# A change to a kernel

A Trainium2 kernel in raw Bass. Each change is traced through the code before it is run; then its result is given, and at the end why.

## The inputs

From the reference program:

~~~python
kernel_name = 'mk_gnn_preln_d2_gnn_r8_7c408c'
~~~

The reference program's inputs, by name, type and shape:

~~~text
x: float32 [6250, 256]
src: int32 [200000]
dst: int32 [200000]
edge_attr_64: float32 [200000, 64]
edge_type_16: int32 [200000]
edge_weight1: float32 [200000, 1]
L0_gnn_Wq: float32 [256, 256]
L0_gnn_Wk: float32 [256, 256]
L0_gnn_Wv: float32 [256, 256]
L0_gnn_W1: float32 [64, 256]
L0_gnn_b1: float32 [256]
L0_gnn_W2: float32 [256, 8]
L0_gnn_b2: float32 [8]
L0_gnn_Wo: float32 [256, 256]
L0_gnn_bo: float32 [256]
L1_gnn_weight: float32 [16, 256, 256]
L1_gnn_gate_weight: float32 [16, 256, 1]
~~~

## The kernel

This version passes the check below. Parts that the changes do not touch are left out, as marked.

~~~python
from contextlib import ExitStack
import concourse.bass as bass
from concourse import mybir
F32 = mybir.dt.float32
BF16 = mybir.dt.bfloat16
I32 = mybir.dt.int32
ALU = mybir.AluOpType
ACT = mybir.ActivationFunctionType
AX = mybir.AxisListType
P = 128
N, E, D, H, FE, RELS = 6250, 200000, 256, 8, 64, 16
HD = D // H
HD1 = HD + 1
BLOCKS = -(-N // P)
NPAD = BLOCKS * P
LAST_ROWS = N - (BLOCKS - 1) * P
GE = 2 * P
GROUPS = 16 * BLOCKS
# ... lines 19 to 21 left out
U = 4
STEPS = GROUPS + BLOCKS - 1
ITERS = STEPS // U
CHUNKS = GROUPS // U
TSTEPS = STEPS + U
TCOLS = 2 * TSTEPS
GCOLS = 2 * GROUPS
PADNODE = NPAD - 1
# ... lines 30 to 41 stand in the diff
    if isinstance(value, int) and value <= 0:
        return
    eng.wait_ge(sem, value)
def hold(eng, sem, value, passed):
    eng.wait_ge(sem, value)
    eng.sem_inc(passed, 1)
def build(nc, x, src, dst, edge_attr, edge_type, edge_weight, wq, wk, wv, w1, b1, w2, b2, wo, bo,
          rel_w, gate_w, out):
    kv_d = nc.dram_tensor("kv_d", [NPAD, KV], F32, kind="Internal").ap()
    dstrow_d = nc.dram_tensor("dstrow_d", [TSTEPS, 2 * P], BF16, kind="Internal").ap()
    pens_d = nc.dram_tensor("pens_d", [TSTEPS, PENS], BF16, kind="Internal").ap()
    line_d = nc.dram_tensor("line_d", [1, CH, LINES], F32, kind="Internal").ap()
# ... lines 54 to 59 left out
    with ExitStack() as ctx:
        def sb(name, shape, dt=F32):
            return ctx.enter_context(nc.sbuf_tensor(name, shape, dt))
# ... lines 63 to 67 left out
        t["gbase"] = t["steps"][64:65, 0:CH]
# ... lines 69 to 93 left out
    def sb(name, shape, dt=F32):
        return ctx.enter_context(nc.sbuf_tensor(name, shape, dt))
    def ps(name, shape, dt=F32):
        return ctx.enter_context(nc.psum_tensor(name, shape, dt))
    def sem(name, n=None):
        if n is None:
            sems.append(nc.alloc_semaphore(name))
            return sems[-1]
        return [sem(f"{name}{i}") for i in range(n)]
    return ctx, sb, ps, sem
B = 7
# ... lines 105 to 108 left out
def projection_tiles(nc):
    ctx, sb, ps, sem = phase(nc)
# ... lines 111 to 121 left out
    p["lines"] = sb("lines", [1, CH, LINE])
# ... lines 123 to 129 left out
    p["stored"] = sem("late_stored")
    p["pens_set"] = sem("pens_set")
    return p
def load_batch(sp, p, x, i):
    wait(sp, p["xn_ready"], B * i)
    last = isinstance(i, int) and i == BATCHES - 1
    full = B - 1 if last else B
    rows = x[bass.ds(i * (B * P), full * P), :].rearrange("(j p) d -> p j d", p=P)
    sp.dma_start(p["xin"][:, 0:3, :], rows[:, 0:3, :]).then_inc(p["x_in"], 16)
    sp.dma_start(p["xin"][:, 3:full, :], rows[:, 3:full, :]).then_inc(p["x_in"], 16)
    if last:
        sp.dma_start(p["xin"][0:LAST_ROWS, B - 1, :], x[(BLOCKS - 1) * P:N, :]).then_inc(p["x_in"], 16)
def edge_tables(nc, t, p, x, wq, wk, wv, src, dst, edge_type, edge_weight, dstrow_d, src_d, rel_d, norm_d, past_d):
    ctx, sb, ps, sem = phase(nc)
    dstrow, drow, pens, lines = p["dstrow"], p["drow"], p["pens"], p["lines"]
    J = -(-GROUPS // P)
    FULL_J = FULL_GROUPS // P
    REST = FULL_GROUPS - FULL_J * P
    PADROWS = GROUPS - FULL_J * P
    with ctx:
# ... lines 150 to 176 left out
        grpf = sb("grpf", [1, TSTEPS])
        moved = sb("moved", [1, TSTEPS])
        goes_on = sb("goes_on", [1, TSTEPS])
        whole = sb("whole", [1, TSTEPS])
        base = sb("base", [1, CH, 1])
        HS = TSTEPS // 2
# ... lines 183 to 194 left out
        link = sem("link")
# ... lines 196 to 207 left out
        stored = sem("stored")
# ... lines 209 to 223 left out
        def _(sp):
# ... lines 225 to 238 left out
            with nc.allow_non_contiguous_dma(reason="784 numbers"):
                sp.dma_start(past_d[:, 0:FULL_J * P].rearrange("a (j p) -> (a p) j", p=P), past[:, 0:FULL_J]).then_inc(stored, 16)
                sp.dma_start(past_d[:, FULL_J * P:GROUPS].rearrange("a p -> p a"), past[0:PADROWS, FULL_J:FULL_J + 1]).then_inc(stored, 16)
            load_batch(sp, p, x, 1)
            sp.wait_ge(turned_taken, 4)
            sp.dma_start(src_d, t_src[:, :]).then_inc(stored, 16)
            sp.wait_ge(turned_taken, 8)
            sp.dma_start(rel_d, t_rel[:, :]).then_inc(stored, 16)
            sp.wait_ge(turned_taken, 12)
            sp.dma_start(norm_d, t_norm[:, :]).then_inc(stored, 16)
            full = TSTEPS // P
            sp.wait_ge(turned_taken, len(jobs) - 4 + ST)
            sp.dma_start(dstrow_d[0:full * P, :].rearrange("(c p) e -> p c e", p=P),
                         dstrow[:, 0:full, :, :].rearrange("s c k p -> s c (k p)")).then_inc(p["stored"], 16)
            sp.dma_start(dstrow_d[full * P:TSTEPS, :],
                         dstrow[0:TSTEPS - full * P, full, :, :].rearrange("s k p -> s (k p)")).then_inc(p["stored"], 16)
            sp.wait_ge(stored, 16 * 5)
        @block.gpsimd
        def _(pool):
# ... lines 258 to 266 left out
            pool.iota(iota_i[:, :], [[1, TSTEPS]], base=0, channel_multiplier=0).then_inc(consts, 1)
            pool.iota(iota_g[:, :], [[P, J]], base=0, channel_multiplier=1).then_inc(consts, 1)
# ... lines 269 to 271 left out
            pool.memset(pens[:, :, :], -BIG).then_inc(p["pens_set"], 1)
        @block.tensor
        def _(pe):
            pe.wait_ge(consts, 8)
            pe.wait_ge(passed_ready, J)
            for half in range(2):
                for j in range(J):
                    rows = P if j < FULL_J else PADROWS
# ... lines 280 to 284 left out
            for n, (f, to, half, k) in enumerate(jobs):
# ... lines 286 to 293 left out
                if n < STEP_JOBS:
                    for i, (j, a, b) in enumerate(spans(half, BLOCKS - 1)):
                        rows = P if j < FULL_J else PADROWS
                        last = nc.tensor.matmul(turned[n % 4][:, a - half * HS:b - half * HS], f[0:rows, j, k::2], pick[0:rows, j, a:b],
                                                start=(i == 0), stop=(b == half * HS + HS), skip_group_check=True)
                else:
                    for j in range(4 * half, min(4 * half + 4, J)):
                        rows = P if j < FULL_J else PADROWS
# ... lines 302 to 306 left out
            def on_line(to, half, column, shift, first, last):
                parts = [(j, max(a, j * P + shift), b) for j, a, b in spans(half, BLOCKS - 1 + shift) if max(a, j * P + shift) < b]
                for i, (j, a, b) in enumerate(parts):
                    rows = P if j < FULL_J else PADROWS
                    done = nc.tensor.matmul(to[0:1, a - half * HS:b - half * HS], column[0:rows, j:j + 1], pick[0:rows, j, a - shift:b - shift],
# ... lines 312 to 318 left out
            for st in range(ST):
# ... lines 320 to 322 left out
                for j in range(max(0, a - BLOCKS + 1) // P, min(J - 1, (b - 1) // P) + 1):
                    rows = P if j < FULL_J else PADROWS
# ... lines 325 to 328 left out
        def _(act):
# ... lines 330 to 339 left out
            for st in range(ST):
                n = len(jobs) + st
                rows = min(P, TSTEPS - st * P)
                act.wait_ge(turned_ready, n + 1)
                nc.scalar.activation(drow[0:rows, st, :], turned[n % 4][0:rows, 0:GE], ACT.Copy).then_inc(drow_ready, 1)
# ... lines 345 to 347 left out
        def _(dve):
            n = [0]
            def done(ins):
                n[0] += 1
                ins.then_inc(link, 1)
                dve.wait_ge(link, n[0])
# ... lines 354 to 361 left out
            for j in range(J):
                rows = P if j < FULL_J else PADROWS
# ... lines 364 to 367 left out
            nc.vector.tensor_scalar(past[:, :], key[:, :], 1.0, None, ALU.add).then_inc(past_ready, 1)
            nc.vector.tensor_scalar(step128[:, :], iota_s[:, :], float(P), None, ALU.mult)
            nc.vector.tensor_copy(first_dst[:, :], dst_f[:, :, 0])
            nc.vector.tensor_scalar(less_last[:, :], dst_f[:, :, GE - 1], -1.0, None, ALU.mult).then_inc(columns_ready, 1)
            nc.vector.tensor_tensor(spread[:, :], dst_f[:, :, 0], dst_f[:, :, GE - 1], ALU.subtract).then_inc(columns_ready, 1)
# ... lines 373 to 384 left out
            for half in range(2):
                a, b = half * HS, half * HS + HS
                nc.vector.scalar_tensor_tensor(out=nbase[:, a:b], in0=count[half][:, 0:HS], scalar=-float(P),
                                               in1=step128[:, a:b], op0=ALU.mult, op1=ALU.add).then_inc(link, 1)
# ... lines 389 to 391 left out
            dve.wait_ge(link, n[0])
            for m, (f, to, half, k) in enumerate(jobs[0:4]):
# ... lines 394 to 396 left out
                nc.vector.tensor_tensor(view, turned[m][:, 0:HS], nbase[:, a:b], ALU.subtract).then_inc(dst_taken, 1)
            dve.wait_ge(typ_in, 16 * 3)
            dve.wait_ge(src_cast, 1)
            nc.vector.scalar_tensor_tensor(out=rel_f, in0=typ_i[:, :, :], scalar=float(NPAD), in1=src_f,
                                           op0=ALU.mult, op1=ALU.add).then_inc(rel_cast, 1)
            for half in range(2):
                a, b = half * HS, half * HS + HS
                nc.vector.tensor_copy(grpf[:, a:b], count[half][0:1, 0:HS])
                nc.vector.tensor_scalar(t["groups"][:, a:b], count[half][32:33, 0:HS], 1.0, None, ALU.add)
                c0 = -(-a // R)
                c1 = min(-(-b // R), CH)
                nc.vector.tensor_scalar(t["gbase"][:, c0:c1], count[half][64:65, R * c0 - a:HS:R][:, 0:c1 - c0], float(GROUPS - R), None, ALU.min)
                nc.vector.scalar_tensor_tensor(out=blkf[:, a:b], in0=count[half][0:1, 0:HS], scalar=-1.0, in1=iota_s[0:1, a:b],
                                               op0=ALU.mult, op1=ALU.add).then_inc(base_ready, 1)
            dve.wait_ge(base_ready, 2)
            nc.vector.tensor_copy(t["block"], blkf[:, :])
            done(nc.vector.memset(moved[:, 0:1], 0.0))
            done(nc.vector.tensor_tensor(moved[:, 1:TSTEPS], grpf[:, 1:TSTEPS], grpf[:, 0:TSTEPS - 1], ALU.subtract))
# ... lines 415 to 419 left out
            for j in range(B):
                nc.vector.tensor_scalar(p["xn"][:, j, :], p["xin"][:, j, :], p["mv"][:, j, 0:1], p["rstd"][:, j, :],
                                        ALU.subtract, ALU.mult).then_inc(p["xn_ready"], 1)
            dve.wait_ge(joint_ready, 2)
            dve.wait_ge(whole_ready, 2)
            for half in range(2):
                a, b = half * HS, half * HS + HS
                nc.vector.scalar_tensor_tensor(out=goes_on[:, a:b], in0=joint[half][0:1, 0:HS], scalar=0.0, in1=moved[:, a:b],
                                               op0=ALU.is_equal, op1=ALU.mult)
                last = nc.vector.tensor_scalar(whole[:, a:b], count[half][0:1, 0:HS], 0.0, None, ALU.is_equal)
            done(last)
# ... lines 431 to 447 stand in the diff
    with eng.Fori(0, pairs) as i:
        body(2 * i + 1, 1, i)
        body(2 * i + 2, 0, i + 1)
    if last > 2 * pairs + 1:
        body(last - 1, 1, pairs)
def node_projections(nc, t, p, q, att, x, kv_d, pens_d, line_d):
    ctx, sb, ps, sem = p["phase"]
# ... lines 455 to 457 left out
    drow, pens, lines = p["drow"], p["pens"], p["lines"]
# ... lines 459 to 462 left out
    with ctx:
# ... lines 464 to 466 left out
        kvo = sb("kvo", [P, B, KV])
# ... lines 468 to 483 left out
        def batches(eng, iteration):
            iteration(0, True)
            with eng.Fori(1, BATCHES - 1) as i:
# ... lines 487 to 489 left out
        def _(sp):
            def stores(i):
                for j in range(B):
                    n = B * i + j
                    sp.wait_ge(kv_ready, n + 1)
                    sp.dma_start(kv_d[bass.ds(n * P, P), :], kvo[:, j, :]).then_inc(kv_stored[j], 16)
            def store_lines(a, b):
# ... lines 497 to 503 stand in the diff
            sp.wait_ge(pens_ready, ST)
# ... lines 505 to 518 stand in the diff
                sp.wait_ge(kv_stored[j], 16 * BATCHES)
            sp.wait_ge(p["stored"], 16 * (2 + 2 + 2 * H + 2))
        @block.gpsimd
        def _(pool):
            pool.memset(kvo[:, :, D:KV], 1.0).then_inc(ones_set, 1)
            pool.memset(att[:, 0, :], 0.0)
        @block.vector
        def _(dve):
            def moments(i, j):
                nc.vector.bn_stats(stats[:, j, :], xin[:, j, :]).then_inc(stats_ready, 1)
            def aggregate(i, js):
                hold(dve, stats_ready, B * i + js[-1] + 1, dve_go)
# ... lines 531 to 536 left out
            def normalise(i, j):
                nc.vector.tensor_scalar(xn[:, j, :], xin[:, j, :], mv[:, j, 0:1], rstd[:, j, :],
                                        ALU.subtract, ALU.mult).then_inc(xn_ready, 1)
            def loaded(i):
                if isinstance(i, int) and i == BATCHES - 1:
                    hold(dve, x_in, 16 * (X_LOADS * BATCHES + 1), dve_go)
                else:
                    hold(dve, x_in, 16 * X_LOADS * (i + 1), dve_go)
            def q_part(part, n):
                return q[:, bass.ds(n, 1), part * D:(part + 1) * D].rearrange("p a d -> p (a d)")
            def split(i, j):
                n = B * i + j
                first = isinstance(i, int) and i == 0
                dve.wait_ge(q0_ready, n + 1)
                nc.vector.scalar_tensor_tensor(out=qr[:, j, :], in0=qq[SLOT[j]][:, 0:D], scalar=HD ** -0.5, in1=q_part(0, n),
                                               op0=ALU.mult, op1=ALU.subtract).then_inc(qr_ready, 1)
# ... lines 553 to 585 left out
            def penalties(st):
                rows = min(P, TSTEPS - st * P)
# ... lines 588 to 590 left out
                nc.vector.tensor_tensor(differs[0:rows, st % 2, 1:GE], d[:, 1:GE], d[:, 0:GE - 1], ALU.not_equal).then_inc(differs_ready, 1)
# ... lines 592 to 594 left out
                nc.vector.tensor_scalar(pens[0:rows, st, 1:GE], differs[0:rows, st % 2, 1:GE], -BIG, None, ALU.mult).then_inc(pens_ready, 1)
# ... lines 596 to 658 left out
IN_RANGE = "counted on the chip: s - BLOCKS < group(s) <= s and below GROUPS, block(s) = s - group(s)"
LOADS = 4
def block_of(nc, eng, t, s):
    return nc.values_load(t["block"][0:1, bass.ds(s, 1)], engines=(eng.engine,), min_val=0, max_val=BLOCKS - 1,
                          skip_runtime_bounds_check_because=IN_RANGE)
def load_four(nc, eng, row, s, low, high):
    _, values = nc.values_load_multi_w_load_instructions(row[:, bass.ds(s, LOADS)], engines=(eng.engine,), min_val=low, max_val=high,
                                                         skip_runtime_bounds_check_because=IN_RANGE)
    return values
# ... lines 668 to 677 stand in the diff
    with ctx:
        w1s = sb("w1s", [P, D])
        w2s = sb("w2s", [P, 2, Q32])
        b1s = sb("b1s", [P, 2])
        b2s = sb("b2s", [P, 1])
        raw = sb("ef_raw", [P, U, P])
        efT = sb("efT", [P, U, P])
        hid = sb("hid", [P, 2, U, P])
        mlp = sb("mlp", [P, P, 2])
        dsts = sb("dsts", [P, 2, U, 2 * P], BF16)
        far_node = sb("far_node", [P, 2 * P], BF16)
        pickT = sb("pickT", [P, PICKS, 2 * P], BF16)
# ... lines 690 to 696 stand in the diff
        pens = sb("pens", [RH, PENS], BF16)
        line = sb("line", [1, LINES - R])
        shift = sb("shift", [RH, R])
        less_head = sb("less_head", [RH, R, H])
        place = sb("place", [RH, R, H])
        firstmax = sb("firstmax", [1, H, R])
        fwd = sb("fwd", [RH, GE])
        top = sb("top", [RH, GE])
        lastmax = sb("lastmax", [1, H, R + 1])
        carried = sb("carried", [1, H, R + 1])
        onward = sb("onward", [1, H, R])
        before = sb("before", [1, RH])
        after = sb("after", [1, RH])
# ... lines 710 to 712 left out
        ends = sb("ends", [RH, 2])
        wgt = sb("wgt", [P, 2, 2, R, H])
        scale = sb("scale", [P, H])
        p_hid = [ps(f"p_hid{i}", [P, 512]) for i in range(2)]
        p_mlp = ps("p_mlp", [P, 512])
        p_q = [ps(f"p_q{i}", [P, 512]) for i in range(2)]
        sums = [ps(f"sums{i}", [P, 512]) for i in range(2)]
# ... lines 720 to 728 stand in the diff
        ef_in = sem("ef_in")
        ef_turned = sem("ef_turned")
        efT_ready = sem("efT_ready")
        hid_done = sem("hid_done", 2)
        hid_ready = sem("hid_ready", 2)
        mlp_done = sem("mlp_done")
        mlp_taken = sem("mlp_taken")
        mlp_stored = sem("mlp_stored")
        dsts_in = sem("dsts_in", 2)
        idx_in = sem("kv_idx_in", 2)
        emlp_in = sem("emlp_in")
        pens_in = sem("pens_in")
# ... lines 741 to 747 stand in the diff
        hot_ready = sem("hot_ready")
        q_done = sem("q_done")
        prod_done = sem("prod_done")
        dots_done = sem("dots_done")
        score_done = sem("score_done")
# ... lines 753 to 755 left out
        link = sem("line_link")
        line_done = sem("line_done")
        line_down = sem("line_down")
        ends_link = sem("ends_link")
# ... lines 760 to 765 left out
        summed = sem("summed")
        added = sem("added")
        scaled = sem("scaled")
        pool_go = sem("at_pool_go")
        dve_go = sem("at_dve_go")
        pe_go = sem("at_pe_go")
        block = ctx.enter_context(nc.Block())
# ... lines 773 to 783 stand in the diff
        def is_chunk(c):
            return not isinstance(c, int) or 0 <= c < CH
        def is_quad(m):
            return not isinstance(m, int) or 0 <= m < CHUNKS
        @block.sync
        def _(sp):
            def load_dsts(m, x):
                if not (isinstance(m, int) and m < 2):
                    sp.wait_ge(pick_ready, U * (m - 1))
                four = dstrow_d[bass.ds(U * m, U), :].rearrange("(a s) e -> a (s e)", a=1)
                sp.dma_start(dsts[:, x, :, :].rearrange("p s e -> p (s e)"), four.to_broadcast([P, 2 * P * U])).then_inc(dsts_in[x], 16)
            def load_idx(c, half):
                if not (isinstance(c, int) and c < 2):
                    sp.wait_ge(prod_done, R * (c - 1))
                sp.dma_start(idx[:, half, :], src_d[:, bass.ds(2 * R * c, 2 * R)]).then_inc(idx_in[half], 16)
            def load_ef(m):
                if not first(m):
                    sp.wait_ge(ef_turned, m)
                if isinstance(m, int) and m == CHUNKS - 1:
                    g = U * m
# ... lines 804 to 806 left out
                else:
                    sp.dma_start(raw[:, :, :], chunks[:, bass.ds(U * m, U), :]).then_inc(ef_in, 16)
            def store_mlp(m):
                sp.wait_ge(mlp_taken, m + 1)
                sp.dma_start(mlp_d[bass.ds(U * H * m, U * H), :], mlp[0:P:Q32 // H, :, :].rearrange("r p k -> r (p k)")).then_inc(mlp_stored, 16)
            def load_chunk(c, quads):
                sp.wait_ge(mlp_stored, 16 * quads)
                if not first(c):
                    sp.wait_ge(score_done, c)
                    sp.wait_ge(place_ready, c)
                g = nc.values_load(t["gbase"][:, bass.ds(c, 1)], engines=(sp.engine,), min_val=0, max_val=GROUPS - R,
                                   skip_runtime_bounds_check_because=IN_RANGE)
                sp.dma_start(emlp[:, :], mlp_d[bass.ds(H * g, RH), :]).then_inc(emlp_in, 16)
                sp.dma_start(shift[:, :], line_d[:, bass.ds(c, 1), LINES - R:LINES].rearrange("a c e -> (a c) e")
                             .to_broadcast([RH, R])).then_inc(shift_in, 16)
                if not first(c):
                    sp.wait_ge(drop_done, c)
# ... lines 824 to 838 stand in the diff
                        store_mlp(m + 1)
            load_idx(0, 0)
            load_dsts(0, 0)
            for k in range(2):
                sp.dma_start(w1s[k * FE:(k + 1) * FE, :], w1[:, :]).then_inc(w_in, 16)
            with nc.allow_non_contiguous_dma(reason="256 numbers"):
# ... lines 845 to 848 left out
                for g in range(U):
# ... lines 850 to 854 left out
            passes(sp, body)
            sp.wait_ge(mlp_stored, 16 * CHUNKS)
        @block.gpsimd
        def _(pool):
            def gather(i, u):
# ... lines 860 to 874 stand in the diff
                    s = SLOTS * i + u
                    if is_step(s):
                        gather(i, u)
                    if is_step(s - R - 4) and (u - R - 4) % R in POOLED:
                        v = u - R - 4
                        weigh(v % SLOTS, 2 * i + v // R, (v // R) % 2)
            pool.memset(w2s[:, :, :], 0.0).then_inc(w2_cleared, 1)
            pool.memset(b2s[:, :], 0.0).then_inc(w2_cleared, 1)
            pool.memset(lastmax[:, :, 0:1], -BIG).then_inc(cleared, 1)
            pool.memset(after[:, :], -BIG).then_inc(cleared, 1)
            for h in range(H):
                pool.memset(less_head[:, :, h:h + 1], -float(h)).then_inc(cleared, 1)
            passes(pool, body)
        @block.scalar
        def _(act):
            def take_ef(m):
                act.wait_ge(ef_turned, m + 1)
                nc.scalar.activation(efT[:, :, :], p_hid[0][:, :].rearrange("p (g e) -> p g e", g=U), ACT.Copy).then_inc(efT_ready, 1)
            def take_hidden(m, half):
                act.wait_ge(hid_done[half], m + 1)
                for k in range(2):
                    nc.scalar.activation(hid[:, k, :, :], p_hid[k][:, :].rearrange("p (g e) -> p g e", g=U), ACT.Relu,
                                         bias=b1s[:, half:half + 1]).then_inc(hid_ready[half], 1)
            def take_mlp(m):
                act.wait_ge(mlp_done, m + 1)
                if not first(m):
                    act.wait_ge(mlp_stored, 16 * m)
                nc.scalar.activation(mlp[:, :, :].rearrange("r p k -> r k p"),
                                     p_mlp[:, 0:2 * P].rearrange("r (k p) -> r k p", k=2),
                                     ACT.Identity, bias=b2s[:, :]).then_inc(mlp_taken, 1)
            def measure(s, x, u, n):
                if u == 0:
                    act.wait_ge(dsts_in[x], 16 * (n + 1))
                if not first(s):
                    act.wait_ge(pick_ready, s)
                nc.scalar.activation(far_node[:, :], dsts[:, x, u, :], ACT.Abs, scale=-1.0, bias=t["node"][:, 0:1]).then_inc(far_ready, 1)
            def pick(s, u):
                act.wait_ge(far_ready, s + 1)
                if not (isinstance(s, int) and s < PICKS):
# ... lines 914 to 916 left out
            def measure_dst(s):
                if not first(s):
                    act.wait_ge(hot_ready, s)
                for k in range(2):
                    nc.scalar.activation(far_dst[:, k, :], t["iota"][:, :], ACT.Abs, scale=-1.0,
                                         bias=t["dst"][:, bass.ds(2 * s + k, 1)]).then_inc(fard_ready, 1)
            def hot(s, x):
                act.wait_ge(fard_ready, 2 * s + 2)
                if not (isinstance(s, int) and s < HOTS2):
                    act.wait_ge(summed, s + 1 - HOTS2)
                nc.scalar.activation(onehot[:, x, :, :], far_dst[:, :, :], ACT.Relu, scale=-1.0,
                                     bias=t["one"][:, 0:1]).then_inc(hot_ready, 1)
            def weights(c, x):
                act.wait_ge(drop_turned, c + 1)
                if not first(c):
                    act.wait_ge(scaled, c)
                nc.scalar.activation(scale[:, :], p_scale, ACT.Exp).then_inc(scale_ready, 1)
                if not (isinstance(c, int) and c < 2):
                    act.wait_ge(weighed, len(OWN) * (c - 1))
                    act.wait_ge(pooled, len(POOLED) * (c - 1))
                nc.scalar.activation(wgt[:, x, :, :, :].rearrange("p k r h -> p k (r h)"),
                                     p_back.rearrange("p (k e) -> p k e", k=2), ACT.Exp).then_inc(wgt_ready, 1)
# ... lines 939 to 948 stand in the diff
                        if u % U < 2:
                            take_hidden(m + 1, u % U)
                        elif u % U == 2:
                            take_mlp(m + 1)
                    if u % U == 3 and is_quad(m + 2):
# ... lines 954 to 956 left out
                    if is_step(s - LATE):
                        hot(s - LATE, (u - LATE) % HOTS2)
                    if u % R == 3 and is_chunk(c):
                        weights(c, (u // R - 1) % 2)
            for s in range(3):
                measure(s, 0, s, 0)
# ... lines 963 to 971 left out
        def _(pe):
            def turn_ef(m):
                pe.wait_ge(ef_in, 16 * (m + 1) if not (isinstance(m, int) and m == CHUNKS - 1) else 16 * (CHUNKS + 1))
                for g in range(U):
# ... lines 976 to 993 left out
            def select(s, u, b):
                pe.wait_ge(pick_ready, s + 1)
                if not (isinstance(s, int) and s < 2):
                    pe.wait_ge(prod_done, s - 1)
# ... lines 998 to 1003 left out
            def score(c, x):
                pe.wait_ge(emlp_in, 16 * (c + 1))
                hold(pe, place_ready, c + 1, pe_go)
                hold(pe, dots_done, R * (c + 1), pe_go)
                if not first(c):
                    hold(pe, wgt_ready, c, pe_go)
# ... lines 1010 to 1014 left out
            def up(c):
                hold(pe, top_done, c + 1, pe_go)
                nc.tensor.transpose(p_line[:, 0:RH], top[:, 0:1], t["ident"][0:RH, 0:RH])
                nc.tensor.transpose(p_line[:, RH:2 * RH], top[:, GE - 1:GE], t["ident"][0:RH, 0:RH]).then_inc(line_up, 1)
            def down(c):
                hold(pe, line_done, c + 1, pe_go)
                nc.tensor.transpose(p_ends[:, 0:1], before[:, :], t["ident"][0:1, 0:1])
                nc.tensor.transpose(p_ends[:, 1:2], after[:, :], t["ident"][0:1, 0:1])
                nc.tensor.matmul(p_scale, first_node[:, :], fall[:, :], start=True, stop=True).then_inc(line_down, 1)
            def turn_drop(c):
                hold(pe, drop_done, c + 1, pe_go)
                for k in range(2):
                    last = nc.tensor.transpose(p_back[:, k * RH:(k + 1) * RH], fwd[:, k::2], t["ident"][0:RH, 0:RH])
                last.then_inc(drop_turned, 1)
            def add_up(s, u, c):
                pe.wait_ge(hot_ready, s + 1)
                if u % R in POOLED:
                    pe.wait_ge(pooled, len(POOLED) * c + POOLED.index(u % R) + 1)
                else:
                    pe.wait_ge(weighed, len(OWN) * c + OWN.index(u % R) + 1)
# ... lines 1035 to 1047 stand in the diff
                            ahead = load_four(nc, pe, t["block"], s if u == 0 else s + 1, 0, BLOCKS - 1)
                        select(s + 1, u + 1, ahead[(u + 1) % LOADS])
                    if is_chunk(c) and u % R < 4:
                        if u % R == 0:
                            score(c, (u // R - 1) % 2)
                        elif u % R == 1:
# ... lines 1054 to 1058 left out
                    if is_quad(m + 1):
                        if u % U == 0:
                            hidden(m + 1, 0)
                        elif u % U == 1:
                            mlp_out(m + 1, 0)
                            hidden(m + 1, 1)
                        elif u % U == 2:
                            mlp_out(m + 1, 1)
                    if u % U == 2 and is_quad(m + 2):
# ... lines 1068 to 1075 left out
            hidden(0, 1)
            mlp_out(0, 1)
            turn_ef(1)
            passes(pe, body)
        @block.vector
# ... lines 1081 to 1090 stand in the diff
                    dve.wait_ge(score_done, n * 2 + u // R - 1)
                nc.vector.tensor_reduce(dots[:, x, :, u % R, :], prod[:, :, :].rearrange("p k (h c) -> p k h c", h=H),
                                        AX.X, ALU.add).then_inc(dots_done, 1)
            def scans(c):
                hold(dve, score_done, c + 1, dve_go)
                hold(dve, pens_in, 16 * (c + 1), dve_go)
                if not first(c):
                    hold(dve, drop_turned, c, dve_go)
                nc.vector.tensor_tensor_scan(fwd[:, :], pens[:, 0:GE], p_score, -BIG, ALU.add, ALU.max).then_inc(fwd_done, 1)
                hold(dve, fwd_done, c + 1, dve_go)
                nc.vector.tensor_tensor_scan(top[:, ::-1], pens[:, 1:GE + 1][:, ::-1], fwd[:, ::-1], -BIG, ALU.add, ALU.max).then_inc(top_done, 1)
            LINKS = 9
            def chain(c, s0):
                def linked(n, scan=False):
                    if scan:
                        hold(dve, link, LINKS * c + n, dve_go)
                    else:
                        dve.wait_ge(link, LINKS * c + n)
                flat = lambda x: x[:, :, :].rearrange("a h r -> a (h r)")
                by_head = lambda x: x.rearrange("a (r h) -> a h r", h=H)
                pen = lambda x, w: line[:, x:x + w].unsqueeze(1).to_broadcast([1, H, w])
                hold(dve, line_in, 16 * (c + 1), dve_go)
                dve.wait_ge(line_up, c + 1)
                nc.vector.tensor_copy(lastmax[:, :, 1:R + 1], by_head(p_line[:, RH:2 * RH])).then_inc(link, 1)
                nc.vector.tensor_copy(firstmax[:, :, :], by_head(p_line[:, 0:RH])[:, :, ::-1]).then_inc(link, 1)
                nc.vector.tensor_scalar(first_node[:, :], t["iota"][0:1, :], t["dst"][0:1, bass.ds(2 * s0, 1)], None,
                                        ALU.is_equal).then_inc(link, 1)
                linked(1, True)
                nc.vector.tensor_tensor_scan(flat(carried), line[:, 0:H * (R + 1)], flat(lastmax), -BIG, ALU.add, ALU.max).then_inc(link, 1)
# ... lines 1120 to 1129 stand in the diff
                linked(9)
                nc.vector.tensor_tensor(fall[:, :], before[:, 0:H], newmax[:, :], ALU.subtract).then_inc(line_done, 1)
            def put(c):
                dve.wait_ge(shift_in, 16 * (c + 1))
                if not first(c):
                    dve.wait_ge(score_done, c)
                nc.vector.scalar_tensor_tensor(out=place[:, :, :], in0=shift[:, :].unsqueeze(2).to_broadcast([RH, R, H]),
                                               scalar=t["node"][0:RH, 0:1], in1=less_head[:, :, :], op0=ALU.subtract,
                                               op1=ALU.is_equal).then_inc(place_ready, 1)
            def drop(c):
                dve.wait_ge(line_down, c + 1)
                nc.vector.tensor_copy(ends[:, :], p_ends).then_inc(ends_link, 1)
                dve.wait_ge(ends_link, 3 * c + 1)
                nc.vector.scalar_tensor_tensor(out=top[:, :], in0=pens[:, 258:258 + GE], scalar=ends[:, 0:1], in1=top[:, :],
                                               op0=ALU.add, op1=ALU.max).then_inc(ends_link, 1)
                dve.wait_ge(ends_link, 3 * c + 2)
                nc.vector.scalar_tensor_tensor(out=top[:, :], in0=pens[:, 514:514 + GE], scalar=ends[:, 1:2], in1=top[:, :],
                                               op0=ALU.add, op1=ALU.max).then_inc(ends_link, 1)
                dve.wait_ge(ends_link, 3 * c + 3)
                nc.vector.tensor_tensor(fwd[:, :], p_score, top[:, :], ALU.subtract).then_inc(drop_done, 1)
# ... lines 1150 to 1156 stand in the diff
                if not first(s):
                    dve.wait_ge(added, s)
                to = att[:, bass.ds(b, 1), :].rearrange("p b (h c) -> p (b h) c", h=H)
                nc.vector.tensor_tensor(to, to, scale[:, :].unsqueeze(2).to_broadcast([P, H, HD1]), ALU.mult).then_inc(scaled, 1)
            def add(s, u, c, b):
                dve.wait_ge(summed, s + 1)
                if u % R == 0:
                    dve.wait_ge(scaled, c + 1)
                if not first(s):
                    dve.wait_ge(added, s)
                to = att[:, bass.ds(b, 1), :].rearrange("p b e -> p (b e)")
                nc.vector.scalar_tensor_tensor(out=to, in0=to, scalar=t["keep"][:, bass.ds(s, 1)], in1=sums[u % 2][:, 0:KV - D],
                                               op0=ALU.mult, op1=ALU.add).then_inc(added, 1)
            def body(i):
                for u in range(SLOTS):
                    s = SLOTS * i + u
# ... lines 1173 to 1175 left out
                    if u % R == R - 1 and is_chunk(c + 1):
                        put(c + 1)
                    if is_chunk(c) and u % R < 3:
# ... lines 1179 to 1196 left out
            dve.wait_ge(added, STEPS)
RING = 16
TURNS = STEPS // RING
GTURNS = GROUPS // RING
HALF = RING // 2
BANKS = 8
LAG = 6
HOTS = 8
assert STEPS % RING == 0 and GROUPS % RING == 0 and TSTEPS >= STEPS
def messages(nc, t, att, x1, x, wo, bo, rel_w, gate_w, msg_d):
    ctx, sb, ps, sem = phase(nc)
    QUARTERS = 4
    with ctx:
# ... lines 1210 to 1268 left out
        def _(sp):
            def load(b, s, n, rows=P):
                wait(sp, x1_ready, b - 1)
                sp.dma_start(xin[0:rows, s, :], x[bass.ds(b * P, rows), :]).then_inc(x_in[s], 16)
            def store(b):
                for q in range(QUARTERS):
# ... lines 1275 to 1277 left out
                    sp.dma_start(table[bass.ds(b * P, P), 4 * q:4 * q + 4, :], msg[:, 4 * q:4 * q + 4, :]).then_inc(msg_stored[q], 16)
# ... lines 1279 to 1281 left out
            sp.dma_start(bos[:, :], bo.rearrange("(a n) -> a n", a=1).to_broadcast([P, D])).then_inc(bo_in, 16)
# ... lines 1283 to 1299 left out
        def _(pool):
            pool.wait_ge(bo_in, 16)
            def add_bias(b, s, n):
                pool.wait_ge(x_in[s], 16 * (n + 1))
                nc.gpsimd.tensor_tensor(xin[:, s, :], xin[:, s, :], bos[:, :], ALU.add).then_inc(xb_ready[s], 1)
# ... lines 1305 to 1313 left out
        def _(dve):
            def normalise(b, s, n):
# ... lines 1316 to 1320 left out
                nc.vector.tensor_tensor(o[:, :, :], a[:, :, 0:HD], rden[:, :, :].to_broadcast([P, H, HD]), ALU.mult).then_inc(o_ready, 1)
            def residual(b, s, n):
# ... lines 1323 to 1325 left out
                nc.vector.tensor_tensor(to, p_o[:, 0:D], xin[:, s, :], ALU.add).then_inc(x1_ready, 1)
# ... lines 1327 to 1330 left out
            def layer_norm(b, s, n):
# ... lines 1332 to 1335 left out
                nc.vector.tensor_scalar(xn[:, :], to, mv[:, 0:1], rstd[:, :], ALU.subtract, ALU.mult).then_inc(xn_ready, 1)
# ... lines 1337 to 1344 left out
            def back(b, s, n, more):
# ... lines 1346 to 1358 left out
        def _(act):
# ... lines 1360 to 1379 left out
            def back(b, s, n, more):
# ... lines 1381 to 1397 left out
        def _(pe):
# ... lines 1399 to 1438 left out
            def back(b, s, n, more):
# ... lines 1440 to 1456 left out
def group_sums(nc, t, x1, msg_d, rel_d, norm_d, past_d, agg, out):
    ctx, sb, ps, sem = phase(nc)
    with ctx:
        onehot = sb("m_oh", [P, HOTS, 2, P])
        idx = sb("m_idx", [P, 2, 2 * HALF], I32)
        rows = sb("m_rows", [P, RING, 2, D])
        norm = sb("m_norm", [P, GCOLS])
        past = sb("m_past", [1, GROUPS], I32)
        sums = [ps(f"m_sums{i}", [P, 512]) for i in range(BANKS)]
# ... lines 1466 to 1469 left out
        gathered = sem("m_gathered", RING)
        weighed = sem("m_weighed")
        summed = sem("m_summed")
# ... lines 1473 to 1477 left out
        pool_go = sem("m_pool_go")
# ... lines 1479 to 1485 left out
        def _(pool):
            def body(i):
                for u in range(RING):
# ... lines 1489 to 1492 left out
                    for k in range(2):
                        c = 2 * (u % HALF) + k
                        pool.indirect_dma_start(rows[:, u, k, :], None, msg_d[:, :],
                                                bass.IndirectOffsetOnAxis(idx[:, u // HALF, c:c + 1], 0)).then_inc(gathered[u], 16)
            turns(pool, body, GTURNS)
        @block.sync
        def _(sp):
# ... lines 1500 to 1502 left out
            def body(i):
                for v in range(2):
# ... lines 1505 to 1508 left out
                    sp.dma_start(idx[:, v, :], rel_d[:, bass.ds(2 * g, 2 * HALF)]).then_inc(idx_in[v], 16)
# ... lines 1510 to 1525 left out
        def _(act):
            def body(i):
                for u in range(RING):
                    g = RING * i + u
                    act.wait_ge(gathered[u], 32 * (i + 1))
# ... lines 1531 to 1536 left out
        def _(pe):
            def body(i):
                for u in range(RING):
# ... lines 1540 to 1552 left out
                    last.then_inc(summed, 1)
            turns(pe, body, TURNS)
        @block.vector
        def _(dve):
            def prepare(i, u):
                s = RING * i + u
                if not (isinstance(i, int) and i == 0 and u < HOTS):
                    dve.wait_ge(summed, s + 1 - HOTS)
# ... lines 1561 to 1563 left out
            def add(s, u, b):
                dve.wait_ge(summed, s + 1)
# ... lines 1566 to 1568 left out
                nc.vector.tensor_tensor(to, to, sums[u % BANKS][:, 0:D].unsqueeze(1), ALU.add).then_inc(added, 1)
                if isinstance(s, int) and s >= GROUPS - 1:
                    leave(s - GROUPS + 1, s)
            def leave(b, s):
                dve.wait_ge(added, s + 1)
                nc.vector.scalar_tensor_tensor(out=agg[:, b, :], in0=agg[:, b, :], scalar=0.0, in1=x1[:, b, :],
                                               op0=ALU.max, op1=ALU.add).then_inc(out_ready, 1)
# ... lines 1576 to 1614 left out
~~~

## The check

Each version is built for the chip and then run in the instruction-level simulator with its race detector on. The run must end, and the outputs must be finite and agree with the reference within bounds. A version can fail by a data race, a semaphore race, a deadlock, NaN or inf, wrong values, a read of memory that it has not written, or a refusal by the build. The simulator fills memory that was never written with NaN and refuses most reads of bytes that still belong to an earlier tile.

## Change 1, to the kernel above

~~~diff
--- before.py
+++ after.py
@@ -30,12 +30,17 @@
 BIG = 1.0e30
 EPS = 1.0e-5
 Q32 = P // U
-R = 8
+R = 16
 CH = STEPS // R
 KV = D + H * HD1
 PENS = 770
-LINE = 44
-LINES = 160
+L_ON = R + 1
+L_BACK = 2 * R + 2
+L_NEXT = 3 * R + 3
+L_SHIFT = 4 * R + 3
+LINE = 5 * R + 4
+PEN_ON = (2 * R + 1) * H
+LINES = PEN_ON + 3 * R
 WIN = 16 * (2 + 1 + 2 + U)
 assert STEPS % (2 * R) == 0 and GROUPS % U == 0 and GROUPS * GE >= E and PADNODE >= N
 def wait(eng, sem, value):
@@ -431,17 +436,17 @@
             step_of = lambda row, past: row[:, past:past + STEPS].rearrange("a (c r) -> a c r", r=R)
             on, all_one = step_of(goes_on, 0), step_of(whole, 0)
             nc.vector.tensor_tensor(lines[:, :, 1:R + 1], on, all_one, ALU.mult)
-            nc.vector.tensor_copy(lines[:, :, 9:9 + R], on)
-            nc.vector.tensor_tensor(lines[:, :, 19:19 + R - 1], step_of(goes_on, 1)[:, :, R - 2::-1],
+            nc.vector.tensor_copy(lines[:, :, L_ON:L_ON + R], on)
+            nc.vector.tensor_tensor(lines[:, :, L_BACK + 1:L_BACK + R], step_of(goes_on, 1)[:, :, R - 2::-1],
                                     all_one[:, :, R - 2::-1], ALU.mult)
-            nc.vector.tensor_copy(lines[:, :, 27:27 + R - 1], step_of(goes_on, 1)[:, :, 0:R - 1])
-            for c in (0, 17, 18, 26):
+            nc.vector.tensor_copy(lines[:, :, L_NEXT:L_NEXT + R - 1], step_of(goes_on, 1)[:, :, 0:R - 1])
+            for c in (0, L_BACK - 1, L_BACK, L_NEXT - 1):
                 nc.vector.memset(lines[:, :, c:c + 1], 0.0)
             nc.vector.tensor_scalar(base[:, :, :], step_of(grpf, 0)[:, :, 0:1], float(GROUPS - R), None, ALU.min)
-            done(nc.vector.memset(lines[:, :, 34:35], 0.0))
-            done(nc.vector.tensor_tensor(lines[:, :, 35:35 + R], step_of(grpf, 0), base[:, :, :].to_broadcast([1, CH, R]), ALU.subtract))
-            nc.vector.tensor_scalar(lines[:, :, 35:35 + R], lines[:, :, 35:35 + R], float(H), None, ALU.mult)
-            nc.vector.tensor_scalar(lines[:, :, 0:35], lines[:, :, 0:35], -1.0, BIG, ALU.add, ALU.mult)
+            done(nc.vector.memset(lines[:, :, L_SHIFT - 1:L_SHIFT], 0.0))
+            done(nc.vector.tensor_tensor(lines[:, :, L_SHIFT:L_SHIFT + R], step_of(grpf, 0), base[:, :, :].to_broadcast([1, CH, R]), ALU.subtract))
+            nc.vector.tensor_scalar(lines[:, :, L_SHIFT:L_SHIFT + R], lines[:, :, L_SHIFT:L_SHIFT + R], float(H), None, ALU.mult)
+            nc.vector.tensor_scalar(lines[:, :, 0:L_SHIFT], lines[:, :, 0:L_SHIFT], -1.0, BIG, ALU.add, ALU.mult)
 def blocks_loop(eng, body, last=BLOCKS):
     body(0, 0, 0)
     pairs = (last - 1) // 2
@@ -497,7 +502,7 @@
                 for h in range(a, b):
                     on, back = (R + 1) * h, (R + 1) * H + R * h
                     sp.dma_start(line_d[:, :, on:on + R + 1], lines[:, :, 0:R + 1]).then_inc(p["stored"], 16)
-                    sp.dma_start(line_d[:, :, back:back + R], lines[:, :, 18:18 + R]).then_inc(p["stored"], 16)
+                    sp.dma_start(line_d[:, :, back:back + R], lines[:, :, L_BACK:L_BACK + R]).then_inc(p["stored"], 16)
             stores(0)
             load_batch(sp, p, x, 2)
             full = TSTEPS // P
@@ -505,14 +510,14 @@
             sp.dma_start(pens_d[0:full * P, :].rearrange("(c p) e -> p c e", p=P), pens[:, 0:full, :]).then_inc(p["stored"], 16)
             sp.dma_start(pens_d[full * P:TSTEPS, :], pens[0:TSTEPS - full * P, full, :]).then_inc(p["stored"], 16)
             store_lines(0, H // 2)
-            sp.dma_start(line_d[:, :, 136:136 + R], lines[:, :, 9:9 + R]).then_inc(p["stored"], 16)
+            sp.dma_start(line_d[:, :, PEN_ON:PEN_ON + R], lines[:, :, L_ON:L_ON + R]).then_inc(p["stored"], 16)
             with sp.Fori(1, BATCHES - 3) as i:
                 stores(i)
                 load_batch(sp, p, x, i + 2)
             stores(BATCHES - 3)
             load_batch(sp, p, x, BATCHES - 1)
             store_lines(H // 2, H)
-            sp.dma_start(line_d[:, :, 144:144 + 2 * R], lines[:, :, 27:27 + 2 * R]).then_inc(p["stored"], 16)
+            sp.dma_start(line_d[:, :, PEN_ON + R:PEN_ON + 3 * R], lines[:, :, L_NEXT:L_NEXT + 2 * R]).then_inc(p["stored"], 16)
             stores(BATCHES - 2)
             stores(BATCHES - 1)
             for j in range(B):
@@ -668,10 +673,17 @@
 SLOTS = 2 * R
 LATE = R + 3
 PICKS = 4
-POOLED = (3, 7)
-OWN = [r for r in range(8) if r not in POOLED]
+POOLED = (R - 1,)
+OWN = [r for r in range(R) if r not in POOLED]
 HOTS2 = 2
 PASSES = STEPS // SLOTS
+QUADS = SLOTS // U
+LANES = 4
+PLACES = SLOTS // LANES
+VW = KV - D
+LANE = PLACES * VW + D
+ARRIVALS = 16
+assert STEPS % SLOTS == 0 and R % ARRIVALS == 0 and SLOTS % LANES == 0
 def attend(nc, t, q, att, edge_attr, w1, b1, w2, b2, kv_d, mlp_d, dstrow_d, pens_d, line_d, src_d):
     ctx, sb, ps, sem = phase(nc)
     RH = R * H
@@ -690,7 +702,7 @@
         far_dst = sb("far_dst", [P, 2, P])
         onehot = sb("onehot", [P, HOTS2, 2, P])
         idx = sb("idx", [P, 2, 2 * R], I32)
-        rows = sb("kv_rows", [P, SLOTS, 2, KV])
+        rows = sb("kv_rows", [P, LANES, 2, LANE])
         prod = sb("prod", [P, 2, D])
         dots = sb("dots", [P, 2, 2, R, H])
         emlp = sb("emlp", [RH, GE])
@@ -720,9 +732,9 @@
         p_soft = ps("p_soft", [P, 512])
         p_score = p_soft[0:RH, 0:GE]
         p_back = p_soft[:, GE:GE + 2 * RH]
-        p_line = p_soft[0:1, GE + 2 * RH:GE + 4 * RH]
-        p_ends = p_soft[0:RH, GE + 2 * RH:GE + 2 * RH + 2]
-        p_scale = p_soft[:, GE + 2 * RH + H:GE + 2 * RH + 2 * H]
+        p_line = p_soft[0:1, GE:GE + 2 * RH]
+        p_ends = p_mlp[0:RH, 2 * P:2 * P + 2]
+        p_scale = p_mlp[:, 2 * P + H:2 * P + 2 * H]
         w_in = sem("w1_in")
         w2_cleared = sem("w2_cleared")
         cleared = sem("at_cleared")
@@ -741,7 +753,7 @@
         line_in = sem("line_in")
         shift_in = sem("shift_in")
         place_ready = sem("place_ready")
-        gathered = sem("kv_in", SLOTS)
+        gathered = sem("kv_in", ARRIVALS)
         far_ready = sem("far_ready")
         pick_ready = sem("pickT_ready")
         fard_ready = sem("fard_ready")
@@ -773,11 +785,20 @@
         chunks = edge_attr[0:FULL_GROUPS * GE, :].rearrange("(g p k) f -> p g (k f)", p=P, k=2)
         def first(i):
             return isinstance(i, int) and i == 0
+        def place_of(u):
+            return u % LANES, (PLACES - 1 - u // LANES) * VW
+        def keys(u):
+            lane, a = place_of(u)
+            return rows[:, lane, :, a:a + D]
+        def values(u):
+            lane, a = place_of(u)
+            return rows[:, lane, :, a + D:a + KV]
         def passes(eng, body):
             body(0)
-            with eng.Fori(1, CHUNKS // 4 - 2) as i:
+            looped = (CHUNKS - 3) // QUADS
+            with eng.Fori(1, looped) as i:
                 body(i)
-            for i in range(CHUNKS // 4 - 2, PASSES + 1):
+            for i in range(looped, PASSES + 1):
                 body(i)
         def is_step(s):
             return not isinstance(s, int) or 0 <= s < STEPS
@@ -824,15 +845,16 @@
                 sp.dma_start(pens[:, :], pens_d[bass.ds(R * c, R), :].unsqueeze(1).to_broadcast([R, H, PENS])).then_inc(pens_in, 16)
                 sp.dma_start(line[:, :], line_d[:, bass.ds(c, 1), 0:LINES - R].rearrange("a c e -> a (c e)")).then_inc(line_in, 16)
             def body(i):
-                for v in range(U):
-                    m = U * i + v
+                for v in range(QUADS):
+                    m = QUADS * i + v
+                    c = 2 * i + v // U
                     if is_step(U * m + U):
                         load_dsts(m + 1, (v + 1) % 2)
-                    if v % 2 == 0 and is_chunk(2 * i + v // 2 + 1):
-                        load_idx(2 * i + v // 2 + 1, (v // 2 + 1) % 2)
-                    if v % 2 == 1 and is_chunk(2 * i + v // 2):
+                    if v % U == 0 and is_chunk(c + 1):
+                        load_idx(c + 1, (v // U + 1) % 2)
+                    if v % U == U - 1 and is_chunk(c):
                         quads = m + 1 if not isinstance(m, int) else min(m + 1, CHUNKS)
-                        load_chunk(2 * i + v // 2, quads)
+                        load_chunk(c, quads)
                     if is_quad(m + 3):
                         load_ef(m + 3)
                     if is_quad(m + 1):
@@ -860,15 +882,19 @@
                 half = u // R
                 if u % R == 0:
                     hold(pool, idx_in[half], 16 * (i + 1), pool_go)
-                if not first(i):
-                    hold(pool, summed, SLOTS * i + u + 1 - SLOTS, pool_go)
+                s = SLOTS * i + u
+                if not (isinstance(s, int) and s < LANES):
+                    hold(pool, prod_done, s + 1 - LANES, pool_go)
+                if not (isinstance(s, int) and s + LANES < SLOTS) and u % 2 == 0:
+                    hold(pool, summed, s + 2 + LANES - SLOTS, pool_go)
+                lane, a = place_of(u)
                 for k in range(2):
                     c = 2 * (u % R) + k
-                    pool.indirect_dma_start(rows[:, u, k, :], None, kv_d[:, :],
-                                            bass.IndirectOffsetOnAxis(idx[:, half, c:c + 1], 0)).then_inc(gathered[u], 16)
+                    pool.indirect_dma_start(rows[:, lane, k, a:a + KV], None, kv_d[:, :],
+                                            bass.IndirectOffsetOnAxis(idx[:, half, c:c + 1], 0)).then_inc(gathered[u % ARRIVALS], 16)
             def weigh(u, c, x):
                 pool.wait_ge(wgt_ready, c + 1)
-                v = rows[:, u, :, D:KV].rearrange("p k (h c) -> p k h c", h=H)
+                v = values(u).rearrange("p k (h c) -> p k h c", h=H)
                 nc.gpsimd.tensor_tensor(v, v, wgt[:, x, :, u % R, :].unsqueeze(3).to_broadcast([P, 2, H, HD1]), ALU.mult).then_inc(pooled, 1)
             def body(i):
                 for u in range(SLOTS):
@@ -939,10 +965,10 @@
             def body(i):
                 for u in range(SLOTS):
                     s = SLOTS * i + u
-                    m = U * i + u // U
+                    m = QUADS * i + u // U
                     c = 2 * i + u // R - 1
                     if is_step(s + 3):
-                        measure(s + 3, (u + 3) // U % 2, (u + 3) % U, 2 * i + (u + 3) // (2 * U))
+                        measure(s + 3, (u + 3) // U % 2, (u + 3) % U, QUADS // 2 * i + (u + 3) // (2 * U))
                     if is_step(s - LATE):
                         measure_dst(s - LATE)
                     if is_quad(m + 1):
@@ -1035,13 +1061,13 @@
                 if not (isinstance(s, int) and s < 2):
                     pe.wait_ge(added, s - 1)
                 for k in range(2):
-                    last = nc.tensor.matmul(sums[u % 2][:, 0:KV - D], onehot[:, u % HOTS2, k, :], rows[:, u % SLOTS, k, D:KV],
+                    last = nc.tensor.matmul(sums[u % 2][:, 0:KV - D], onehot[:, u % HOTS2, k, :], values(u % SLOTS)[:, k, :],
                                             start=(k == 0), stop=(k == 1))
                 last.then_inc(summed, 1)
             def body(i):
                 for u in range(SLOTS):
                     s = SLOTS * i + u
-                    m = U * i + u // U
+                    m = QUADS * i + u // U
                     c = 2 * i + u // R - 1
                     if is_step(s + 1):
                         if u == 0 or (u + 1) % LOADS == 0:
@@ -1081,10 +1107,10 @@
         def _(dve):
             def dot(s, u, n, x):
                 dve.wait_ge(q_done, s + 1)
-                dve.wait_ge(gathered[u], 32 * (n + 1))
+                dve.wait_ge(gathered[u % ARRIVALS], 32 * (SLOTS // ARRIVALS * n + u // ARRIVALS + 1))
                 if not first(s):
                     dve.wait_ge(dots_done, s)
-                nc.vector.tensor_tensor(prod[:, :, :], p_q[u % 2][:, :].rearrange("p (k d) -> p k d", k=2), rows[:, u, :, 0:D],
+                nc.vector.tensor_tensor(prod[:, :, :], p_q[u % 2][:, :].rearrange("p (k d) -> p k d", k=2), keys(u),
                                         ALU.mult).then_inc(prod_done, 1)
                 dve.wait_ge(prod_done, s + 1)
                 if u % R == 0 and not (isinstance(s, int) and s < 2 * R):
@@ -1120,10 +1146,10 @@
                 linked(2, True)
                 nc.vector.tensor_tensor_scan(flat(onward), line[:, H * (R + 1):H * (2 * R + 1)], flat(firstmax), -BIG, ALU.add, ALU.max).then_inc(link, 1)
                 linked(4)
-                nc.vector.tensor_tensor(by_head(before[:, :]), carried[:, :, 0:R], pen(136, R), ALU.add).then_inc(link, 1)
+                nc.vector.tensor_tensor(by_head(before[:, :]), carried[:, :, 0:R], pen(PEN_ON, R), ALU.add).then_inc(link, 1)
                 nc.vector.tensor_copy(lastmax[:, :, 0:1], carried[:, :, R:R + 1]).then_inc(link, 1)
                 linked(5)
-                nc.vector.tensor_tensor(by_head(after[:, :])[:, :, 0:R - 1], onward[:, :, R - 2::-1], pen(144, R - 1),
+                nc.vector.tensor_tensor(by_head(after[:, :])[:, :, 0:R - 1], onward[:, :, R - 2::-1], pen(PEN_ON + R, R - 1),
                                         ALU.add).then_inc(link, 1)
                 linked(6)
                 nc.vector.tensor_tensor(newmax[:, :], before[:, 0:H], onward[:, :, R - 1], ALU.max).then_inc(link, 1)
@@ -1150,7 +1176,7 @@
             def weigh(s, u, c, x):
                 if u % R == OWN[0]:
                     dve.wait_ge(wgt_ready, c + 1)
-                v = rows[:, u, :, D:KV].rearrange("p k (h c) -> p k h c", h=H)
+                v = values(u).rearrange("p k (h c) -> p k h c", h=H)
                 nc.vector.tensor_tensor(v, v, wgt[:, x, :, u % R, :].unsqueeze(3).to_broadcast([P, 2, H, HD1]), ALU.mult).then_inc(weighed, 1)
             def rescale(s, c, b):
                 dve.wait_ge(scale_ready, c + 1)
~~~

### Trace

1. Hunks in order.
- Constants: `R` 8 to 16; line-table offsets become `L_*` and `PEN_ON`.
- Edge tables: `lines` columns renamed.
- `store_lines`, two other `line_d` DMAs: renamed columns.
- `POOLED=(15,)`, `OWN`, `QUADS`, `LANES`, `PLACES`, `LANE`, `ARRIVALS`.
- `rows` becomes `[P, 4, 2, LANE]` with overlapping places.
- PSUM: `p_line` moves onto `p_back`; `p_ends`, `p_scale` move from `p_soft` to `p_mlp`.
- `gathered`: 16 semaphores.
- `place_of`, `keys`, `values`, loop bounds in `passes`.
- SP body, gather waits, ACT/PE quad numbering, `add_up`, `dot`, `chain`, `weigh` follow.

2. Constants. BLOCKS = 49, GROUPS = 784, STEPS = 832, TSTEPS = 836, CH = 52, RH = 128, SLOTS = 32, PASSES = 26, CHUNKS = 196, QUADS = 8. `STEPS % 32` is 0. L_ON = 17, L_BACK = 34, L_NEXT = 51, L_SHIFT = 67, LINE = 84, PEN_ON = 33*8 = 264, LINES = 312. With R = 8 the formulas give 9, 18, 27, 35, 44, 136 and 160, the old numbers.

3. Line table coverage. Columns 1..16, 17..32, 35..49 and 51..65 are computed; 0, 33, 34, 50 and 66 are memset; 67..82 hold shifts. The last store takes 51..82 into 264+16..311, so the tail 296..311 is the shift row. `store_lines` writes 17*h (up to 135) and 136+16*h (up to 263), then 264..279. All 312 columns are written. The total stays 2+2+16+2 stores, as awaited.

4. Do overlapping places in `rows` lose data? Place of u: lane u%4, a = (7 - u//4)*264. Gather s writes [a, a+520). Its upper part covers keys of s-4, at a+264. `hold(pool, prod_done, s + 1 - LANES)` closes that. Its lower part covers values of s-28, at [a-8, a+256), which need summed ≥ s-27. At even u the hold asks for s-26, enough also for the following odd slot. First trip: s = 28 asks for 2, covering steps 0 and 1. Middle: s = 64 asks for 38, and step 36 needs 37. Last place u = 28: a = 0, top place ends at 2368 = LANE. Closed.

5. Arrivals. Slots u and u+16 share a semaphore. Gather s+16 is issued after prod_done s+13, and that product already waited for gather s. `32 * (2*n + u // 16 + 1)` gives 32, 64, 96 in order, so early increments of a later gather cannot satisfy the wait.

6. Can Pool and PE block each other? The pooled row 15 is weighed by Pool in slot 35, after gather 35, which needs prod_done 32. PE reaches `add_up(15)` in slot 35, after `select` of steps through 36 has been issued. `select(32)` was in slot 31, so Pool is free. No cycle.

7. Loop bounds. `looped` = 193//8 = 24, so i = 1..23 dynamically; m reaches 191 and m+3 = 194, short of the special quad 195. SP's chunk c is loaded at m = 4c+3 with quads = 4c+4, the four quads holding groups through 16c+15. Good for c = 0 and c = 1. The tail i = 24, 25, 26 uses integer bounds.

8. Space. `rows` goes from 66560 to 75776 bytes and the printed small tiles add about 4.8 KB. The tables in `t`, plus `q`, are declared in omitted lines, so a total cannot be formed.

9. `p_line` on `p_back`, columns 256..511 of `p_soft`. `score(c)` holds `wgt_ready` c, so ACT has read the old `p_back` before `up(c)` writes. `turn_drop` holds `drop_done`, which follows DVE's reads of `p_line`. Closed.

10. `p_ends` now lies at `p_mlp[0:128, 256:258]`, `p_scale` at 264..271; the MLP output is at 0..255. Bytes are disjoint, but the 2 KiB bank is one. Which engines touch it at once? In the PE body the branch chain runs `score`, then `elif u % R == 1:`, five omitted lines that fit `up`, `down`, `turn_drop`; then `elif u % U == 2: mlp_out(m + 1, 1)`. So at u%16 = 2 PE issues `down(c)` into `p_mlp`, its last matmul incrementing `line_down`, and directly after it `mlp_out(m+1, 1)` into the same bank.

11. DVE's `drop(c)` does `dve.wait_ge(line_down, c + 1)` and then `tensor_copy(ends, p_ends)`, a read of that bank on all four quadrants. Does anything hold PE's `mlp_out(m+1, 1)` until this read ends? Its natural inputs are `hid_ready[1]` from ACT's `take_hidden(m+1, 1)`, queued a slot earlier and independent of `ends`. The next PE hold on DVE's drop is `drop_done` in `turn_drop`, slot 3. The body of `mlp_out` is omitted but untouched, and had no reason to wait for `ends_link`. ACT's `take_mlp(m+1)` also reads `p_mlp` in slot 2 with no printed order against DVE's copy. The Trainium skill's PSUM page says two engines on one bank × quadrant collide even on disjoint columns, reads against reads included, and gives the rule of guarding by bank. In the old code the copy read `p_soft`, whose next PE writer was `turn_drop`, behind `drop_done`. That protection does not extend to `p_mlp`. At c = 0 the race is already present.

12. A second effect in the same place. `mlp_out(m+1, 0)` was issued in slot 1 and the other half in slot 2, with one `mlp_done` per quad; `take_mlp` reads only 256 columns for two halves of 128 hidden units, so the halves appear to accumulate in PSUM. Between them `down` runs `matmul(p_scale, ..., start=True)` over all 128 partitions. By the same skill page, such a start clears written-bits of the whole bank, so half 1 would replace half 0's partial sum in one quad of every four. The flags in `mlp_out` are omitted, so this rests on inference. It would give finite wrong scores.

13. ACT's read of `p_scale` in slot 3 precedes its `take_hidden` in slot 4, which should gate `mlp_out` in slot 5. That access appears ordered.

14. Weighing: the ring of gathered rows, line offsets and loop bounds close. The moved `p_ends` does not: DVE reads bank `p_mlp` while PE writes it and ACT reads it, with nothing between. The accumulation loss is seen only when outputs are compared, so the unordered bank access is expected first, in the first chunk.

Verdict before the run: it fails with a data race (chance of passing: 17 in 100).

### Result

The version failed with a data race.

~~~text
PsumBankConflict: PSUM bank conflict (core 0): DVE READ(p_mlp) and the earlier PE WRITE(p_mlp) both use PSUM bank 2, partitions 0-31, and nothing orders them: the earlier instruction is PE instruction #640 and engine DVE is only synchronized with PE instructions through #639.
Prior Instruction I-6554 :  PE Matmult wait:S[hid_ready1]>=12 out=[dt.float32@p_mlp_set:[[512, 32], [1, 256]]] in=[dt.float32@hid_set:[[1024, 128], [512, 2], [1, 128]], dt.float32@w2s_set+32:[[64, 128], [1, 32]]] start_tensor_calc=False stop_tensor_calc=True tile_size=(128, 32) tile_position=(0, 0) 
Current Instruction I-11398 : DVE TensorCopy wait:S[line_down]>=1 out=[dt.float32@ends_set:[[2, 128], [1, 2]]] in=[dt.float32@p_mlp_set+256:[[512, 128], [1, 2]]]  update:S[ends_link]++1
~~~

## Trying a fix

Step 11 found this fault: I-11398 is its `ends` copy, waiting for `line_down` 1, and I-6554, PE #640, is `mlp_out`'s second half, just past #639. Step 12's clearing needs curing too, so `p_ends` and `p_scale` must leave `p_mlp`, at times when `p_soft` is free.

~~~diff
--- before.py
+++ after.py
@@ -734,6 +734,6 @@
         p_back = p_soft[:, GE:GE + 2 * RH]
         p_line = p_soft[0:1, GE:GE + 2 * RH]
-        p_ends = p_mlp[0:RH, 2 * P:2 * P + 2]
-        p_scale = p_mlp[:, 2 * P + H:2 * P + 2 * H]
+        p_ends = p_soft[0:RH, GE:GE + 2]
+        p_scale = p_soft[:, 0:H]
         w_in = sem("w1_in")
         w2_cleared = sem("w2_cleared")
@@ -1046,8 +1046,8 @@
                 hold(pe, line_done, c + 1, pe_go)
                 nc.tensor.transpose(p_ends[:, 0:1], before[:, :], t["ident"][0:1, 0:1])
-                nc.tensor.transpose(p_ends[:, 1:2], after[:, :], t["ident"][0:1, 0:1])
-                nc.tensor.matmul(p_scale, first_node[:, :], fall[:, :], start=True, stop=True).then_inc(line_down, 1)
+                nc.tensor.transpose(p_ends[:, 1:2], after[:, :], t["ident"][0:1, 0:1]).then_inc(line_down, 1)
             def turn_drop(c):
                 hold(pe, drop_done, c + 1, pe_go)
+                nc.tensor.matmul(p_scale, first_node[:, :], fall[:, :], start=True, stop=True)
                 for k in range(2):
                     last = nc.tensor.transpose(p_back[:, k * RH:(k + 1) * RH], fwd[:, k::2], t["ident"][0:RH, 0:RH])
~~~

`line_done` frees `p_line` before `p_ends` overwrites it; `drop_done` frees `p_ends` and `p_score` before `turn_drop` writes `p_back` and `p_scale`. ACT reads both after `drop_turned`, and `score` holds `wgt_ready` before reuse. `first_node` and `fall` stay until the next `line_up`. `p_mlp` again holds only the MLP. No space is added. The main risk is a later fault in the overlapping rows or omitted schedules, so passing is likely but not sure. Chance of passing: 77 in 100.

The patched version passed the check.

The patch cures the fault: the simulator run confirms that no reported conflict is left, though the patched version was not run on a chip. It gives up one overlap, since `matmul(p_scale, ...)` now starts only after `drop_done`. A hold on `ends_link` before `mlp_out`'s second half would order the copy but leave step 12's clearing. The run did not test the two hunks apart, and step 12 still leans on the left-out body of `mlp_out` for half 0.

## Why change 1 failed

The deciding rule, in the message and on the Trainium skill's PSUM page, is order per bank × quadrant, disjoint columns included. The passing kernel kept both views in `p_soft`, where the next PE writer, `turn_drop`, holds `drop_done`, which follows the copy. On a chip the page measures error 1004 and wrong reads when such streams overlap, so a chip can meet this fault, though this kernel was not run on one.

The trace in hindsight. The forecast verdict was right. Steps 10 and 11 decided it, naming the instruction pair, the bank, slot 2 of the chunk and c = 0; the message bears them out. Steps 10 to 12 leaned on the omitted body of `mlp_out` and the PE branch chain, and step 8 could form no space total. The message prints `start_tensor_calc=False` on half 1, which supports step 12, but a loss of half 0's sum was not seen in a run, because the check of change 1 ended with the conflict and the patched version takes `p_scale` out of `p_mlp`. The likely conflict between ACT's `take_mlp` and the copy was not reported and also goes. The pass of the patched version supports the closings of steps 4 to 7, and of step 9, since `p_line` still lies on `p_back`, in the simulator only. Step 13 is not tested, as its view moved.

To carry over. When a PSUM view moves into another tensor's bank, check that any two accesses by different engines to the same bank × quadrant are ordered, and check whether a `start=True` matmul into the view falls inside an open accumulation there; disjoint columns protect neither.
